# A change to a kernel

A Trainium2 kernel in raw Bass. Each change is traced through the code before it is run; then its result is given, and at the end why.

## The kernel

This version passes the check below. Parts that the changes do not touch are left out, as marked.

~~~python
from contextlib import ExitStack
import numpy as np
import concourse.bass as bass
from concourse import mybir
ALU = mybir.AluOpType
ACT = mybir.ActivationFunctionType
F32 = mybir.dt.float32
I32 = mybir.dt.int32
AX_X = mybir.AxisListType.X
P = 128
EPS = 1e-5
ALPHA = 0.2
# ... lines 13 to 15 left out
STEPS = {
    "tensor": [
        ("b_res", 1), ("b_bcast", 1), ("q_ffn2", 2), ("b_pturn", 1), ("q_scatter", 2), ("b_att", 1),
        ("m_xbc_a", 3), ("a_turn", 0), ("m_xbc_b", 3), ("m_da", 3), ("g_turn", 2), ("a_mlp1.0", 0),
        ("g_proj", 2), ("a_mlp1.1", 0), ("g_bcast", 2), ("m_cum_col", 3), ("a_fc.0", 0), ("a_fc.1", 0),
        ("a_bcast", 0), ("m_cb", 3), ("g_pturn", 2), ("q_route", 1), ("m_xrow", 3), ("g_att", 2),
        ("a_att.0", 0), ("a_att.1", 0), ("q_gather", 1), ("q_ffn1.0", 1), ("m_y.0", 3), ("m_y.1", 3),
        ("a_uturn", 0), ("q_ffn1.1", 1), ("m_yturn", 3), ("a_mlp2", 0), ("m_out", 3), ("m_turn", 2),
        ("b_proj", 0), ("m_z", 2),
    ],
    "scalar": [
        ("b_proj", 1), ("m_z", 3), ("m_dt_exp", 3), ("b_exp", 1), ("b_pturn", 1), ("b_att", 1), ("b_elu_b", 1),
        ("a_turn", 0), ("m_xbc_a", 3), ("m_xbc_b", 3), ("g_turn", 2), ("g_proj", 2), ("a_mlp1", 0),
        ("m_silu", 3), ("g_exp", 2), ("g_pturn", 2), ("a_factors", 0), ("q_route", 1), ("a_fcol", 0),
        ("m_xrow", 3), ("m_decay.0", 3), ("g_att", 2), ("a_att", 0), ("q_gather", 1), ("m_decay.1", 3),
        ("a_elu_b", 0), ("m_yturn", 3), ("q_gelu_a", 1), ("m_gated", 3), ("a_mlp2", 0), ("m_turn", 2),
        ("q_gelu_c", 1),
    ],
    "vector": [
        ("q_ffn2", 2), ("b_proj", 1), ("a_stats", 0), ("b_mask", 1), ("b_lrelu", 1), ("b_max", 1),
        ("q_scatter", 2), ("m_gate", 3), ("b_pturn", 1), ("q_x2", 2), ("g_stats", 2), ("a_norm", 0),
# ... lines 37 to 50 stand in the diff
        ("a_load", 0), ("m_spread", 3), ("a_residual", 0), ("m_store", 3),
    ],
}
def log1p_coefficients(degree):
    nodes = (1 + np.cos(np.pi * (np.arange(64) + 0.5) / 64)) / 18
    root = np.sqrt(nodes)
    return [float(c) for c in np.polynomial.polynomial.polyfit(nodes, np.arctanh(root) / root, degree)]
def gnn_ffn_mamba_kernel(nc, x, adj, mlp1_w, mlp1_b, mlp2_w, mlp2_b, W_fc, a_fc, W_hand, a_hand,
                         wr, br, w1, b1, w2, b2, gW, ga, W_in, conv_w, conv_b, dt_bias, A_log, D_skip,
                         norm_w, W_out, W_lin, b_lin, out):
    B, N, D = x.shape
    H = mlp1_w.shape[1]
    F = w1.shape[1]
    DI = W_out.shape[0]
    NH = D_skip.shape[0]
    HD = DI // NH
    DS = (conv_w.shape[0] - DI) // 2
    TAPS = conv_w.shape[1]
    U = N // P
    KD = D // P
    KH = H // P
    KF = F // P
    KI = DI // P
    KX = KI + 1
    TOPK = max(1, int(0.5 * N)) - 1
    PAD = TAPS - 1
# ... lines 77 to 80 left out
    with ExitStack() as ctx:
        def sb(name, shape, dt=F32):
            return ctx.enter_context(nc.sbuf_tensor(name, shape, dt))
# ... lines 84 to 100 left out
        w_in = sb("w_in", [P, KD, W_in.shape[1]])
        w_conv = sb("w_conv", [P, KX, TAPS])
        c_conv = sb("c_conv", [P, KX])
# ... lines 104 to 112 left out
        earlier = sb("earlier", [P, U, N])
# ... lines 114 to 172 left out
        rank = sb("rank", [P, U])
        pick = sb("pick", [P, U, P])
        pickT = sb("pickT", [P, N])
        selT = sb("selT", [P, KD, P])
        ga_ = sb("ga_", [P, KF, P])
        gsq = sb("gsq", [P, KF, P])
# ... lines 179 to 185 stand in the diff
        bT = sb("bT", [DS, N])
        cT = sb("cT", [DS, N])
        dt_raw = sb("dt_raw", [P, U * NH])
        dt_a = sb("dt_a", [P, U * NH])
        dt_e = sb("dt_e", [P, U * NH])
        dt_p = sb("dt_p", [P, U * NH])
# ... lines 192 to 196 left out
        cumcol = sb("cumcol", [P, U, NH])
        cumB = sb("cumB", [P, NH, N])
        dec0 = sb("dec0", [P, NH, N])
        dec1 = sb("dec1", [P, NH, P])
# ... lines 201 to 215 left out
        M0, M1, M2 = bank("M0"), bank("M1"), bank("M2")
        def two(b):
            return b[:, :].rearrange("p (u n) -> p u n", u=2)
        def rows1(half, u, extra=0):
            return (A0, A1)[u][:, 0:D + extra] if half == 0 else A2[:, u * D:(u + 1) * D]
        NAMES = """a_stats a_rstd a_xn a_xT_ps a_xT  q_stats q_rstd q_xn
            g_stats g_rstd g_xn g_xT_ps g_xT  m_stats m_rstd m_xn m_xT_ps m_xT
            o1_ps o1_ready h1_ps h1_a h1_b f1_ready fb_ps top_ready gcol_ready
            arg_ready args_ready fac_ready bd_ready low_ready p1_ready y1_ps r1_ready e1_ready e1m_ready
            e1x_ready u1_ready u1T_ps z1_ready o2_ps o2_ready x1_ready
            b_h_ps b_hp b_fc b_fb_ps b_sc b_lr b_nmax b_pr b_pT_ps b_pT b_rr b_y_ps b_ea b_eb b_ec b_ue
            res_ps v1_ready
            g_h_ps g_hp g_fc g_fb_ps g_sc g_lr g_nmax g_pr g_pT_ps g_pT g_rr g_y_ps g_ea g_eb g_ue
            wsum_ready w_ps wrow_ready wcol_ready counts_ready rank_ready pick_ready sel_ps sel_ready
            up_ps ga_ready gsq_ready gpl_ready gq_ready gt_ready gl_ready yff_ps yff_ready sc_ps xs_ready
# ... lines 231 to 237 stand in the diff
        x0_loaded = sem("x0_loaded")
        cum_stored = sem("cum_stored")
        cum_spread = sem("cum_spread")
        out_stored = sem("out_stored")
# ... lines 242 to 248 stand in the diff
        a_gat_b = yg
        w_out_s = dec0[:, 0:KI, 0:D]
        w_outT = dec0[:, KI:KI + KD + 2, 0:D]
        w_lin_s = ygT[:, 0:KD, 0:D]
        a_log_s = dt_a[:, 0:NH]
        with nc.Block() as setup:
# ... lines 255 to 259 left out
            loads.append((adj_i.bitcast(I32), adj.rearrange("(u p) n -> p u n", p=P)))
# ... lines 261 to 274 left out
            loads.append((w_conv[:], conv_w.rearrange("(k p) t -> p k t", p=P)))
# ... lines 276 to 285 left out
            loads.append((c_conv[:], col(conv_b, KX)))
# ... lines 287 to 295 left out
            def _(sp):
                with nc.allow_non_contiguous_dma("parameters, once"):
                    for dst, src in loads:
                        sp.dma_start(dst, src).then_inc(LD, 16)
# ... lines 300 to 326 left out
            def _(v):
# ... lines 328 to 335 left out
                done(nc.vector.tensor_scalar(adj_f, adj_i.bitcast(I32), 0, None, ALU.is_gt))
                settle()
                done(nc.vector.tensor_scalar(mask0[:], adj_f, -1.0, NEG, ALU.add, ALU.mult))
                settle()
                done(nc.vector.tensor_reduce(rs["g"][:], adj_f, AX_X, ALU.add))
# ... lines 341 to 345 left out
                for u in range(U):
                    done(nc.vector.tensor_scalar(mask1[:, u, :], mask0[:, u, :], nmax["g"][:, u:u + 1], None, ALU.add))
# ... lines 348 to 365 left out
                for m in range(KD):
                    v.wait_ge(PEs, m + 1)
                    done(nc.vector.tensor_copy(w_outT[:, 2 * m:2 * m + 2, :].rearrange("p a n -> p (a n)"),
                                               (A0, A1)[m][:, :]))
                v.wait_ge(PEs, KD + 1)
                for t in range(KI):
# ... lines 372 to 378 stand in the diff
                act.wait_ge(LD, 16 * len(loads))
                nc.scalar.activation(dt_e[:, 0:NH], a_log_s, ACT.Exp).then_inc(AC, 1)
            @setup.tensor
            def _(pe):
                pe.wait_ge(LD, 16 * len(loads))
                pe.wait_ge(PL, 3)
# ... lines 385 to 391 left out
                for t in range(KI):
                    for m in range(KD):
                        last = nc.tensor.matmul((M0, M1)[t // 2][:, (t % 2) * D:(t % 2 + 1) * D],
# ... lines 395 to 397 left out
        def turns(eng, name, steps):
# ... lines 399 to 401 left out
            def turn(t):
                for step, lag in order:
                    b = t - lag
                    if not (isinstance(b, int) and not 1 <= b <= B):
# ... lines 406 to 412 left out
        def parts(name, step, count):
            return {f"{name}.{i}": lambda b, i=i: step(b, i) for i in range(count)}
        def nth(b, per, i):
            return b * per - (per - i)
        def before(eng, semaphore, b):
            if not (isinstance(b, int) and b < 2):
                eng.wait_ge(semaphore, b - 1)
        block = ctx.enter_context(nc.Block())
        @block.sync
        def _(sp):
            def a_load(b):
                before(sp, S["a_xn"], b)
                sp.dma_start(x_in[:], x[b - 1].rearrange("(u p) d -> p u d", p=P)).then_inc(x_loaded, 16)
            def a_residual(b):
                before(sp, S["x1_ready"], b)
                sp.dma_start(x0[:], x[b - 1].rearrange("(u p) d -> p u d", p=P)).then_inc(x0_loaded, 16)
            def m_spread(b):
# ... lines 430 to 432 left out
                sp.dma_start(cumB[:], cum_dram.partition_broadcast(P)).then_inc(cum_spread, 16)
# ... lines 434 to 440 left out
        def _(pool):
# ... lines 442 to 444 left out
            def gate(semaphore, b, part=0):
                after(semaphore, b)
                c = GATES.setdefault((semaphore.name, part), len(GATES))
                nc.gpsimd.tensor_tensor(gate_cols[:, c:c + 1], ones[:, 0:1], ones[:, 0:1], ALU.add)
            def rstd_of(k):
                def step(b):
                    after(S[f"{k}_stats"], nth(b, 2, 2))
                    nc.gpsimd.tensor_tensor(var[k][:], mv[k][:, :, 1], epsilon[:], ALU.add).then_inc(S[f"{k}_rstd"], 1)
                    after(S[f"{k}_rstd"], nth(b, 2, 1))
                    nc.gpsimd.tensor_tensor(rstd[k][:], var[k][:], power[:], ALU.pow).then_inc(S[f"{k}_rstd"], 1)
                return step
            def a_elu_a(b):
                gate(S["e1_ready"], b)
                nc.gpsimd.tensor_scalar(e1m[:], e1[:], 1.0, None, ALU.min).then_inc(S["e1m_ready"], 1)
            def clip(k):
                def step(b):
                    gate(S[f"{k}_ea"], b)
                    nc.gpsimd.tensor_scalar(eb[k][:], ea[k][:], 1.0, None, ALU.min).then_inc(S[f"{k}_eb"], 1)
                return step
            def q_turn(b):
                if not (isinstance(b, int) and b < 2):
                    gate(S["x2_ready"], b - 1)
                after(S["q_xn"], b)
                nc.gpsimd.tensor_tensor(xs[:], x1[:], xn["q"][:], ALU.add).then_inc(S["xs_ready"], 1)
            def q_gelu_b(b):
                gate(S["gsq_ready"], b)
                nc.gpsimd.tensor_scalar(gpl[:], gsq[:], GELU_CUBE, 1.0, ALU.mult, ALU.add).then_inc(S["gpl_ready"], 1)
            def m_turn(b):
                if not (isinstance(b, int) and b < 2):
                    gate(out_stored, 16 * (b - 1))
                after(S["m_xn"], b)
                nc.gpsimd.tensor_tensor(x3b[:], x3[:], c_lin[:, None, :].to_broadcast([P, U, D]),
                                        ALU.add).then_inc(S["x3b_ready"], 1)
            def m_dt(b):
                after(S["dt_copied"], b)
                nc.gpsimd.tensor_tensor(dt_a[:], dt_raw[:], c_dt[:, :, :].rearrange("p u h -> p (u h)"),
                                        ALU.add).then_inc(S["dt_a_ready"], 1)
            CHAIN = 13
            def m_dt_log(b):
                gate(S["dt_e_ready"], b)
                w = dt_w
                links = [
                    lambda: nc.gpsimd.tensor_tensor(w[0][:], dt_e[:], twos[:], ALU.add),
# ... lines 488 to 491 left out
                    lambda: nc.gpsimd.tensor_tensor(w[5][:], w[4][:], log_c[:, 3, :], ALU.add),
                    lambda: nc.gpsimd.tensor_tensor(w[6][:], w[5][:], w[3][:], ALU.mult),
                    lambda: nc.gpsimd.tensor_tensor(w[7][:], w[6][:], log_c[:, 2, :], ALU.add),
                    lambda: nc.gpsimd.tensor_tensor(w[8][:], w[7][:], w[3][:], ALU.mult),
                    lambda: nc.gpsimd.tensor_tensor(w[9][:], w[8][:], log_c[:, 1, :], ALU.add),
                    lambda: nc.gpsimd.tensor_tensor(w[10][:], w[9][:], w[3][:], ALU.mult),
                    lambda: nc.gpsimd.tensor_tensor(w[11][:], w[10][:], log_c[:, 0, :], ALU.add),
# ... lines 499 to 501 left out
                for i, link in enumerate(links):
                    if i:
                        pool.wait_ge(S["dt_chain"], nth(b, CHAIN, i))
                    link().then_inc(S["dt_chain"], 1)
                after(S["dt_chain"], b * CHAIN)
                nc.gpsimd.tensor_tensor(dt[:, :, :].rearrange("p u h -> p (u h)"), w[12][:], dt_p[:],
                                        ALU.add).then_inc(S["dt_ready"], 1)
            def m_da(b):
# ... lines 510 to 523 stand in the diff
                nc.gpsimd.tensor_tensor(xdt[:, :, :].rearrange("p u (h d) -> p (u h) d", h=NH), heads,
                                        dt8[:, :, :].rearrange("p u h -> p (u h)")[:, :, None]
                                        .to_broadcast([P, U * NH, HD]), ALU.mult).then_inc(S["xdt_ready"], 1)
                after(S["xdt_ready"], b)
                for u in range(U):
                    last = nc.gpsimd.tensor_tensor(xr[:, u, :].rearrange("p (h d) -> p h d", h=NH),
                                                   xr[:, u, :].rearrange("p (h d) -> p h d", h=NH),
                                                   d_row[:, :, None].to_broadcast([P, NH, HD]), ALU.mult)
                last.then_inc(S["dx_ready"], 1)
            def m_rms(b):
                gate(S["ss_ready"], b)
                nc.gpsimd.tensor_scalar(ms[:], ss[:], 1.0 / DI, 4.0 * EPS, ALU.mult, ALU.add)\
                    .then_inc(S["rms_ready"], 1)
                after(S["rms_ready"], nth(b, 2, 1))
                nc.gpsimd.tensor_tensor(rms[:], ms[:], power[:], ALU.pow).then_inc(S["rms_ready"], 1)
# ... lines 539 to 545 stand in the diff
            def evac_T(k, src):
                def step(b):
                    act.wait_ge(S[f"{k}_xT_ps"], b)
                    nc.scalar.copy(xT[k][:], two(src)).then_inc(S[f"{k}_xT"], 1)
                return step
            def a_mlp1(b):
                for ps, i, m0 in ((A1, 1, 0), (A2, 2, 2)):
                    act.wait_ge(S["o1_ps"], nth(b, 2, i))
                    for m in (m0, m0 + 1):
                        last = nc.scalar.activation(o1T[:, m, :], ps[:, (m - m0) * N:(m - m0 + 1) * N], ACT.Relu,
                                                    bias=c_mlp1[:, m:m + 1])
                last.then_inc(S["o1_ready"], 1)
            def a_fcol(b):
                act.wait_ge(S["f1_ready"], b)
                for u in range(U):
                    last = nc.scalar.activation(h1[:, u, 0, 0:D], (A0, A1)[u][:, 0:D], ACT.Identity, bias=1.0)
                last.then_inc(S["h1_a"], 1)
            def a_factors(b):
                act.wait_ge(S["gcol_ready"], b)
                nc.scalar.activation(bcol[:], gcol[:], ACT.Exp)
                nc.scalar.activation(dcol[:], gcol[:], ACT.Exp, scale=ALPHA).then_inc(S["bd_ready"], 1)
                act.wait_ge(S["args_ready"], b)
                nc.scalar.activation(fac[:], args[:], ACT.Exp).then_inc(S["fac_ready"], 1)
                act.wait_ge(S["fac_ready"], b)
                act.wait_ge(S["bd_ready"], b)
                for u in range(U):
                    last = nc.scalar.activation(low[:, u, :], fac[:, 1, :], ACT.Copy, scale=dcol[:, u:u + 1])
                last.then_inc(S["low_ready"], 1)
            def a_att(b):
                act.wait_ge(S["r1_ready"], b)
                for half in range(H // D):
                    act.wait_ge(S["y1_ps"], nth(b, 2, half + 1))
                    for u in range(U):
                        last = nc.scalar.activation(e1[:, u, half * D:(half + 1) * D], rows1(half, u), ACT.Exp,
                                                    bias=-1.0, scale=r1[:, u:u + 1])
                last.then_inc(S["e1_ready"], 1)
            def a_elu_b(b):
                act.wait_ge(S["e1m_ready"], b)
                nc.scalar.activation(e1x[:], e1m[:], ACT.Exp, bias=-1.0).then_inc(S["e1x_ready"], 1)
            def a_mlp2(b):
                act.wait_ge(S["o2_ps"], b)
                for m in range(KD):
                    last = nc.scalar.activation(o2T[:, m, :], A1[:, m * N:(m + 1) * N], ACT.Relu,
                                                bias=c_mlp2[:, m:m + 1])
                last.then_inc(S["o2_ready"], 1)
            def proj(k, banks):
                def step(b):
                    act.wait_ge(S[f"{k}_fc"], b)
                    for u in range(U):
                        last = nc.scalar.activation(hp[k][:, u, :], banks[u][:, 0:D], ACT.Identity, bias=1.0)
                    last.then_inc(S[f"{k}_hp"], 1)
                return step
            def softmax(k):
                def step(b):
                    act.wait_ge(S[f"{k}_nmax"], b)
                    for u in range(U):
                        last = nc.scalar.activation(pr[k][:, u, :], lr[k][:, u, :], ACT.Exp,
                                                    bias=nmax[k][:, u:u + 1], accum_out=rs[k][:, u:u + 1])
                    last.then_inc(S[f"{k}_pr"], 1)
                return step
            def pturn(k, ps):
                def step(b):
                    act.wait_ge(S[f"{k}_pT_ps"], b)
                    nc.scalar.copy(pT[k][:], two(ps)).then_inc(S[f"{k}_pT"], 1)
                return step
            def elu_exp(k, ps):
                def step(b):
                    act.wait_ge(S[f"{k}_y_ps"], b)
                    act.wait_ge(S[f"{k}_rr"], b)
                    for u in range(U):
                        last = nc.scalar.activation(ea[k][:, u, :], two(ps)[:, u, :], ACT.Exp, bias=-1.0,
                                                    scale=rr[k][:, u:u + 1])
                    last.then_inc(S[f"{k}_ea"], 1)
                return step
            def b_elu_b(b):
                act.wait_ge(S["b_eb"], b)
                nc.scalar.activation(ec[:], eb["b"][:], ACT.Exp, bias=-1.0).then_inc(S["b_ec"], 1)
            def q_route(b):
                act.wait_ge(S["w_ps"], b)
                nc.scalar.activation(wrow[:], Q0[:, 0:N], ACT.Identity, bias=c_route[:, 0:1])\
                    .then_inc(S["wrow_ready"], 1)
            def q_gather(b):
                act.wait_ge(S["sel_ps"], b)
                nc.scalar.copy(pickT[:], Q0[:, 0:N])
                nc.scalar.copy(selT[:], Q0[:, N:].rearrange("p (k r) -> p k r", k=KD)).then_inc(S["sel_ready"], 1)
            def q_gelu_a(b):
                act.wait_ge(S["ga_ready"], b)
                nc.scalar.activation(gsq[:], ga_[:], ACT.Square).then_inc(S["gsq_ready"], 1)
# ... lines 634 to 647 stand in the diff
                act.wait_ge(S["dt_abs"], b)
                nc.scalar.activation(dt_p[:], dt_a[:], ACT.Relu)
                nc.scalar.activation(dt_e[:], dt_w[13][:], ACT.Exp, scale=-1.0).then_inc(S["dt_e_ready"], 1)
            def m_silu(b):
                act.wait_ge(S["conv"], nth(b, 3, 3))
                before(act, S["ss_ready"], b)
                nc.scalar.activation(th[:], acc[:], ACT.Tanh, scale=0.5).then_inc(S["th_ready"], 1)
            def m_z(b):
                for u in range(U):
                    act.wait_ge(S["z_ps"], nth(b, 3, u + 1))
                    last = nc.scalar.copy(dt_raw[:, u * NH:(u + 1) * NH], (M1, M0)[u][:, D:D + NH])
                    if u == U - 1:
                        last.then_inc(S["dt_copied"], 1)
                    nc.scalar.activation(tz[:, u, 0:D], (M1, M0)[u][:, 0:D], ACT.Tanh, scale=0.5)\
                        .then_inc(S["tz_ready"], 1)
                act.wait_ge(S["z_ps"], nth(b, 3, 3))
                nc.scalar.activation(tz[:, :, D:], two(M2), ACT.Tanh, scale=0.5).then_inc(S["tz_ready"], 1)
            def m_xrow(b):
                for u in range(U):
                    act.wait_ge(S["xr_ps"], nth(b, 2, u + 1))
# ... lines 668 to 676 stand in the diff
                    last = nc.scalar.activation(ysq[:, u, :], yg[:, u, :], ACT.Square, accum_out=ss[:, u:u + 1])
                last.then_inc(S["ss_ready"], 1)
            def m_yturn(b):
                for i, ps in ((1, M0), (2, M1)):
                    act.wait_ge(S["yT_ps"], nth(b, 2, i))
                    last = nc.scalar.copy(ygT[:, 2 * i - 2:2 * i, :], two(ps))
                last.then_inc(S["yT_ready"], 1)
            turns(nc.scalar, "scalar", dict(
                a_turn=evac_T("a", A0), g_turn=evac_T("g", Q0), m_turn=evac_T("m", M0),
                a_mlp1=a_mlp1, a_fcol=a_fcol, a_factors=a_factors, a_att=a_att, a_elu_b=a_elu_b, a_mlp2=a_mlp2,
                b_proj=proj("b", (A0, A2)), g_proj=proj("g", (Q0, Q1)),
                b_exp=softmax("b"), g_exp=softmax("g"), b_pturn=pturn("b", A2), g_pturn=pturn("g", Q1),
# ... lines 689 to 691 left out
                **parts("m_decay", m_decay, 2), m_xrow=m_xrow, m_gated=m_gated, m_yturn=m_yturn))
        @block.vector
        def _(v):
            def stats(k, src, ready):
                def step(b):
                    v.wait_ge(*((x_loaded, 16 * b) if ready is None else (S[ready], b)))
                    for u in range(U):
                        last = nc.vector.bn_stats(bn[k][:, u, :], src[:, u, :])
                    last.then_inc(S[f"{k}_stats"], 1)
                    v.wait_ge(S[f"{k}_stats"], nth(b, 2, 1))
# ... lines 702 to 706 left out
            def norm(k, src):
                def step(b):
                    v.wait_ge(S[f"{k}_rstd"], nth(b, 2, 2))
                    for u in range(U):
                        last = nc.vector.tensor_scalar(xn[k][:, u, :], src[:, u, :], mv[k][:, u, 0:1],
                                                       rstd[k][:, u:u + 1], ALU.subtract, ALU.mult)
                    last.then_inc(S[f"{k}_xn"], 1)
                return step
            def a_fc(b):
                v.wait_ge(S["h1_ps"], nth(b, 2, 1))
                nc.vector.tensor_scalar(h1[:, :, 1, 0:D], two(A2), 1.0, None, ALU.add).then_inc(S["h1_b"], 1)
            def a_fcol(b):
                v.wait_ge(S["h1_ps"], nth(b, 2, 2))
# ... lines 720 to 722 left out
            def a_maxima(b):
# ... lines 724 to 726 left out
                nc.vector.tensor_scalar(arg[:], A2[:, 0:N], top[:, 0:1], 1.0 - ALPHA, ALU.add, ALU.mult)\
                    .then_inc(S["arg_ready"], 1)
                nc.vector.tensor_scalar(gcol[:], f1[:, :, 1], top[:, 0:1], None, ALU.subtract)\
# ... lines 730 to 734 left out
            def a_probs(b):
# ... lines 736 to 740 left out
            def a_att(b):
                v.wait_ge(S["y1_ps"], nth(b, 2, 1))
# ... lines 743 to 745 left out
            def a_elu_c(b):
# ... lines 747 to 754 left out
            def a_uturn(b):
                for i, ps, c in ((1, A2, 0), (2, A0, 2)):
                    v.wait_ge(S["u1T_ps"], nth(b, 2, i))
                    last = nc.vector.scalar_tensor_tensor(out=z1T[:, c:c + 2, :].rearrange("p c n -> p (c n)"), in0=ps[:, :],
                                                   scalar=-1.0, in1=o1T[:, c:c + 2, :].rearrange("p c n -> p (c n)"),
                                                          op0=ALU.add, op1=ALU.add)
# ... lines 761 to 768 left out
            def mask(k, ps, m):
                def step(b):
                    v.wait_ge(S[f"{k}_fb_ps"], b)
                    for u in range(U):
                        last = nc.vector.scalar_tensor_tensor(out=sc[k][:, u, :], in0=m[:, u, :],
                                                              scalar=fc[k][:, u, 0:1], in1=ps[:, N:2 * N],
                                                              op0=ALU.add, op1=ALU.add)
# ... lines 776 to 794 left out
            def elu_max(k, ps, e, ready):
                def step(b):
                    v.wait_ge(S[ready], b)
                    for u in range(U):
                        last = nc.vector.scalar_tensor_tensor(out=ue[k][:, u, :], in0=two(ps)[:, u, :],
# ... lines 800 to 803 left out
            def b_x1(b):
                v.wait_ge(S["b_ue"], b)
                v.wait_ge(S["res_ps"], b)
                nc.vector.scalar_tensor_tensor(out=v1[:, :, :].rearrange("p u d -> p (u d)"), in0=A1[:, :], scalar=-1.0,
                                               in1=ue["b"][:, :, :].rearrange("p u d -> p (u d)"), op0=ALU.add,
                                               op1=ALU.add).then_inc(S["v1_ready"], 1)
                v.wait_ge(S["v1_ready"], b)
                v.wait_ge(x0_loaded, 16 * b)
                before(v, S["xs_ready"], b)
                nc.vector.scalar_tensor_tensor(out=x1[:], in0=v1[:], scalar=0.0, in1=x0[:], op0=ALU.max, op1=ALU.add)\
                    .then_inc(S["x1_ready"], 1)
            def g_x3(b):
                v.wait_ge(S["g_ue"], b)
                before(v, S["x3b_ready"], b)
                nc.vector.scalar_tensor_tensor(out=x3[:], in0=ue["g"][:], scalar=-1.0, in1=x2[:], op0=ALU.add,
                                               op1=ALU.add).then_inc(S["x3_ready"], 1)
# ... lines 820 to 826 left out
            def q_route_col(b):
# ... lines 828 to 833 left out
            def q_rank(b):
                v.wait_ge(S["wcol_ready"], b)
                spare = gsq[:, :, :].rearrange("p (a c) r -> p a (c r)", a=4)
                for u in range(U):
                    nc.vector.tensor_scalar(spare[:, 2 * u, :], wrow[:], wcol[:, u:u + 1], None,
                                            ALU.is_gt, ALU.add, accum_out=above[:, u:u + 1])
# ... lines 840 to 845 left out
                nc.vector.tensor_tensor(rank[:], above[:], ties[:], ALU.add).then_inc(S["rank_ready"], 1)
# ... lines 847 to 850 left out
            def q_gelu_a(b):
                for i, ps, k in ((1, Q0, 0), (2, Q1, KF // 2)):
                    v.wait_ge(S["up_ps"], nth(b, 2, i))
                    last = nc.vector.tensor_tensor(ga_[:, k:k + KF // 2, :], ps[:, :].rearrange("p (k r) -> p k r", r=P),
                                                   c_up[:, k:k + KF // 2, None].to_broadcast([P, KF // 2, P]), ALU.add)
# ... lines 856 to 859 left out
            def q_ffn2(b):
                v.wait_ge(S["gt_ready"], b)
                nc.vector.scalar_tensor_tensor(out=gl[:], in0=gt[:], scalar=1.0, in1=ga_[:], op0=ALU.add, op1=ALU.mult)\
                    .then_inc(S["gl_ready"], 1)
            def q_scatter(b):
                v.wait_ge(S["yff_ps"], b)
                nc.vector.tensor_tensor(yff[:], Q0[:, 0:D], c_down[:], ALU.add).then_inc(S["yff_ready"], 1)
            def q_x2(b):
                v.wait_ge(S["sc_ps"], b)
                v.wait_ge(S["xs_ready"], b)
                for u in range(U):
                    last = nc.vector.scalar_tensor_tensor(out=x2[:, u, :], in0=two(Q1)[:, u, :], scalar=wcol[:, u:u + 1],
# ... lines 872 to 886 stand in the diff
                c = acc
                nc.vector.scalar_tensor_tensor(out=xc[:, 0:KI, :], in0=th[:, 0:KI, :], scalar=1.0, in1=c[:, 0:KI, :],
                                               op0=ALU.add, op1=ALU.mult)
                nc.vector.scalar_tensor_tensor(out=bT[:], in0=th[0:DS, KI, :], scalar=1.0, in1=c[0:DS, KI, :],
                                               op0=ALU.add, op1=ALU.mult)
                nc.vector.scalar_tensor_tensor(out=cT[:], in0=th[DS:, KI, :], scalar=1.0, in1=c[DS:, KI, :],
# ... lines 893 to 904 stand in the diff
            def m_gate(b):
                for i, (cols, z) in enumerate(((tz[:, 0, 0:D], M1[:, 0:D]), (tz[:, 1, 0:D], M0[:, 0:D]),
                                               (tz[:, :, D:], two(M2)))):
                    v.wait_ge(S["tz_ready"], nth(b, 3, i + 1))
# ... lines 909 to 927 stand in the diff
                nc.vector.tensor_tensor(xr[:, u, :], (M1, M2)[u][:, :], xr[:, u, :], ALU.add)\
                    .then_inc(S["ysum"], 1)
                v.wait_ge(S["ysum"], nth(b, 2, u + 1))
                nc.vector.tensor_tensor(yg[:, u, :], xr[:, u, :], gz[:, u, :], ALU.mult)\
                    .then_inc(S["yg_ready"], 1)
            def m_out(b):
                v.wait_ge(S["out_ps"], b)
                v.wait_ge(S["rms_ready"], nth(b, 2, 2))
                v.wait_ge(S["x3b_ready"], b)
                for u in range(U):
                    last = nc.vector.scalar_tensor_tensor(out=x4[:, u, :], in0=two(M2)[:, u, :], scalar=rms[:, u:u + 1],
                                                          in1=x3b[:, u, :], op0=ALU.mult, op1=ALU.add)
                last.then_inc(S["x4_ready"], 1)
            turns(nc.vector, "vector", dict(
                a_stats=stats("a", x_in, None), q_stats=stats("q", x1, "x1_ready"),
                g_stats=stats("g", x2, "x2_ready"), m_stats=stats("m", x3, "x3_ready"),
                a_norm=norm("a", x_in), q_norm=norm("q", x1), g_norm=norm("g", x2), m_norm=norm("m", x3),
                a_fc=a_fc, a_fcol=a_fcol, a_maxima=a_maxima, a_probs=a_probs, a_att=a_att, a_elu_c=a_elu_c,
                a_uturn=a_uturn, b_proj=fcol("b", (A0, A2)), g_proj=fcol("g", (Q0, Q1)), b_mask=mask("b", A0, mask0),
                g_mask=mask("g", Q0, mask1), b_lrelu=lrelu("b"), g_lrelu=lrelu("g"),
                b_max=rowmax("b"), g_max=rowmax("g"), b_pturn=rowsum("b"),
                g_pturn=rowsum("g"), b_elu_c=elu_max("b", A2, ec, "b_ec"), g_elu_b=elu_max("g", Q1, eb["g"], "g_eb"),
                b_x1=b_x1, g_x3=g_x3, q_route=q_route, q_route_col=q_route_col, q_rank=q_rank,
# ... lines 951 to 957 stand in the diff
            def spread_column(row, column):
                return nc.tensor.transpose(row, column.to_broadcast([P, P]), ident[:])
            def turn_rows(k, ps, freed=None):
                def step(b):
                    pe.wait_ge(S[f"{k}_xn"], b)
                    if freed is not None:
                        before(pe, S[freed], b)
                    for c in range(KD):
                        for u in range(U):
                            last = nc.tensor.transpose(ps[:, c * N + u * P:c * N + (u + 1) * P],
# ... lines 968 to 970 left out
            def a_mlp1(b, i):
                pe.wait_ge(S["a_xT"], b)
                before(pe, S[("v1_ready", "b_ue")[i]], b)
                ps, m0 = ((A1, 0), (A2, 2))[i]
                for m in (m0, m0 + 1):
                    for k in range(KD):
                        last = nc.tensor.matmul(ps[:, (m - m0) * N:(m - m0 + 1) * N],
# ... lines 978 to 996 left out
            def a_att(b, half):
# ... lines 998 to 1005 left out
            def a_uturn(b):
                pe.wait_ge(S["u1_ready"], b)
                for ps, c0 in ((A2, 0), (A0, 2)):
                    for c in (c0, c0 + 1):
                        for u in range(U):
                            last = nc.tensor.transpose(ps[:, (c - c0) * N + u * P:(c - c0) * N + (u + 1) * P],
# ... lines 1012 to 1020 left out
            def proj(k, ready, src, w, banks):
                def step(b):
                    pe.wait_ge(S[ready], b)
                    for u in range(U):
                        for c in range(KD):
                            last = nc.tensor.matmul(banks[u][:, 0:D + 2], src[:, c, u * P:(u + 1) * P], w[:, c, :],
# ... lines 1027 to 1029 left out
            def bcast(k, ps):
                def step(b):
                    pe.wait_ge(S[f"{k}_hp"], b)
                    for u in range(U):
                        last = spread_column(ps[:, N + u * P:N + (u + 1) * P], fc[k][:, u, 1:2])
# ... lines 1035 to 1043 left out
            def pturn(k, ps):
                def step(b):
                    pe.wait_ge(S[f"{k}_pr"], b)
                    for j in range(U):
                        for u in range(U):
                            last = nc.tensor.transpose(ps[:, j * N + u * P:j * N + (u + 1) * P],
# ... lines 1050 to 1052 left out
            def att(k, ps):
                def step(b):
                    pe.wait_ge(S[f"{k}_pT"], b)
                    pe.wait_ge(S[f"{k}_hp"], b)
                    for u in range(U):
                        for j in range(U):
                            last = nc.tensor.matmul(ps[:, u * D:(u + 1) * D], pT[k][:, j, u * P:(u + 1) * P],
# ... lines 1060 to 1062 left out
            def q_route(b):
                pe.wait_ge(S["wsum_ready"], b)
                before(pe, S["g_sc"], b)
# ... lines 1066 to 1077 left out
            def q_ffn1(b, i):
                pe.wait_ge(S["sel_ready"], b)
                if i:
                    before(pe, S["g_ue"], b)
                ps, m0 = ((Q0, 0), (Q1, KF // 2))[i]
                for m in range(m0, m0 + KF // 2):
                    for c in range(KD):
                        last = nc.tensor.matmul(ps[:, (m - m0) * P:(m - m0 + 1) * P], w_up[:, c, m * P:(m + 1) * P],
# ... lines 1086 to 1098 left out
            def xbc_tile(ps, at, k):
                for c in range(KD):
                    last = nc.tensor.matmul(ps[:, at:at + N], w_in[:, c, X0 + k * P:X0 + (k + 1) * P], xT["m"][:, c, :],
                                            start=(c == 0), stop=(c == KD - 1))
                return last
            def m_xbc_a(b):
                pe.wait_ge(S["gz_ready"], nth(b, 3, 1))
                xbc_tile(M1, N, 4).then_inc(S["xbc_ps"], 1)
                pe.wait_ge(S["gz_ready"], nth(b, 3, 3))
                xbc_tile(M2, 0, 0)
                xbc_tile(M2, N, 1).then_inc(S["xbc_ps"], 1)
            def m_xbc_b(b):
                xbc_tile(M0, 0, 2)
                xbc_tile(M0, N, 3).then_inc(S["xbc_ps"], 1)
            def m_z(b):
                pe.wait_ge(S["m_xT"], b)
                for u in range(U):
                    for c in range(KD):
                        last = nc.tensor.matmul((M1, M0)[u][:, 0:D + NH], xT["m"][:, c, u * P:(u + 1) * P],
                                                w_in[:, c, Z0:Z0 + D + NH], start=(c == 0), stop=(c == KD - 1))
                    last.then_inc(S["z_ps"], 1)
                before(pe, S["x4_ready"], b)
                for u in range(U):
                    for c in range(KD):
                        last = nc.tensor.matmul(M2[:, u * D:(u + 1) * D], xT["m"][:, c, u * P:(u + 1) * P],
                                                w_in[:, c, Z1:Z1 + DI - D], start=(c == 0), stop=(c == KD - 1))
# ... lines 1125 to 1131 stand in the diff
            def m_cum_col(b):
                pe.wait_ge(S["cumT_ready"], b)
                for u in range(U):
                    last = nc.tensor.transpose(M1[:, u * P:(u + 1) * P], cumT[:, u * P:(u + 1) * P], ident[:])
                last.then_inc(S["cumc_ps"], 1)
            def m_cb(b):
                pe.wait_ge(S["xc_ready"], b)
                pe.wait_ge(S["cumcol_ready"], b)
                nc.tensor.matmul(M1[:, 0:N], bT[:, 0:P], cT[:, :], start=True, stop=True)
                nc.tensor.matmul(M1[:, N:N + P], bT[:, P:], cT[:, P:], start=True, stop=True).then_inc(S["cb_ps"], 1)
# ... lines 1142 to 1148 stand in the diff
                    last.then_inc(S["xr_ps"], 1)
            def m_y(b, u):
                pe.wait_ge(S["mix_ready"], nth(b, 2, u + 1))
                pe.wait_ge(S["xdt_ready"], b)
                for h in range(NH):
                    for s in range(u + 1):
                        lhsT = dec0[:, h, u * P:(u + 1) * P] if s == 0 else dec1[:, h, :]
                        last = nc.tensor.matmul((M1, M2)[u][:, h * HD:(h + 1) * HD], lhsT,
                                                xdt[:, s, h * HD:(h + 1) * HD], start=(s == 0), stop=(s == u))
                last.then_inc(S["y_ps"], 1)
            def m_yturn(b):
                pe.wait_ge(S["yg_ready"], nth(b, 2, 2))
                for ps, c0 in ((M0, 0), (M1, 2)):
                    for c in (c0, c0 + 1):
                        for u in range(U):
                            last = nc.tensor.transpose(ps[:, (c - c0) * N + u * P:(c - c0) * N + (u + 1) * P],
                                                       yg[:, u, c * P:(c + 1) * P], ident[:])
                    last.then_inc(S["yT_ps"], 1)
            def m_out(b):
                pe.wait_ge(S["yT_ready"], b)
                for u in range(U):
                    for c in range(KI):
                        last = nc.tensor.matmul(M2[:, u * D:(u + 1) * D], ygT[:, c, u * P:(u + 1) * P], w_comb[:, c, :],
                                                start=(c == 0), stop=(c == KI - 1))
                last.then_inc(S["out_ps"], 1)
            turns(nc.tensor, "tensor", dict(
                a_turn=turn_rows("a", A0, "b_sc"), g_turn=turn_rows("g", Q0),
                m_turn=turn_rows("m", M0, "yT_ready"), **parts("a_mlp1", a_mlp1, 2), **parts("a_fc", a_fc, 2),
                a_bcast=a_bcast, **parts("a_att", a_att, H // D), a_uturn=a_uturn,
                a_mlp2=a_mlp2, b_proj=proj("b", "o2_ready", o2T, w_hand, (A0, A2)),
                g_proj=proj("g", "g_xT", xT["g"], w_gat, (Q0, Q1)), b_res=b_res, b_bcast=bcast("b", A0),
                g_bcast=bcast("g", Q0), b_pturn=pturn("b", A2), g_pturn=pturn("g", Q1), b_att=att("b", A2),
                g_att=att("g", Q1), q_route=q_route, q_gather=q_gather, **parts("q_ffn1", q_ffn1, 2),
                q_ffn2=q_ffn2, q_scatter=q_scatter, m_xbc_a=m_xbc_a, m_xbc_b=m_xbc_b, m_z=m_z, m_da=m_da,
                m_cum_col=m_cum_col, m_cb=m_cb, m_xrow=m_xrow, **parts("m_y", m_y, U), m_yturn=m_yturn, m_out=m_out))
# ... lines 1184 to 1187 left out
def kernel(**inputs):
# ... lines 1189 to 1194 left out
    for name in _INS:
        a = _np.ascontiguousarray(inputs[name])
        arrays[f"in_{name}"] = a
        args.append(nc.dram_tensor(f"in_{name}", a.shape, _mybir.dt.from_np(a.dtype), kind="ExternalInput").ap())
    args.append(nc.dram_tensor("out_0", inputs["x"].shape, F32, kind="ExternalOutput").ap())
# ... lines 1200 to 1202 left out
~~~

## The check

Each version is built for the chip and then run in the instruction-level simulator with its race detector on. The run must end, and the outputs must be finite and agree with the reference within bounds. A version can fail by a data race, a semaphore race, a deadlock, NaN or inf, wrong values, a read of memory that it has not written, or a refusal by the build. The simulator fills memory that was never written with NaN and refuses most reads of bytes that still belong to an earlier tile.

## Change 1, to the kernel above

~~~diff
--- before.py
+++ after.py
@@ -37,14 +37,14 @@
         ("b_elu_c", 1), ("g_norm", 2), ("b_x1", 1), ("m_scan", 3), ("q_stats", 1), ("m_conv_b.0", 3),
         ("g_proj", 2), ("m_conv_b.1", 3), ("g_mask", 2), ("m_conv_b.2", 3), ("g_lrelu", 2), ("q_norm", 1),
         ("a_fc", 0), ("m_cum_col", 3), ("g_max", 2), ("m_silu", 3), ("a_fcol", 0), ("q_route", 1),
-        ("g_pturn", 2), ("a_maxima", 0), ("m_decay.0", 3), ("a_probs", 0), ("q_route_col", 1), ("m_cb", 3),
-        ("q_rank", 1), ("a_att", 0), ("m_decay.1", 3), ("m_mix.0", 3), ("m_mix.1", 3), ("a_elu_c", 0),
+        ("g_pturn", 2), ("a_maxima", 0), ("a_probs", 0), ("q_route_col", 1), ("m_cb", 3),
+        ("q_rank", 1), ("a_att", 0), ("m_mix.0", 3), ("m_mix.1", 3), ("a_elu_c", 0),
         ("g_elu_b", 2), ("m_y.0", 3), ("m_y.1", 3), ("a_uturn", 0), ("g_x3", 2), ("m_stats", 2),
         ("q_gelu_a", 1), ("m_norm", 2), ("q_gelu_b", 1), ("m_out", 3),
     ],
     "gpsimd": [
         ("m_dt", 3), ("a_norm", 0), ("m_dt_log", 3), ("b_elu_a", 1), ("g_norm", 2), ("m_da", 3),
-        ("m_conv_a", 3), ("q_norm", 1), ("q_turn", 1), ("m_xrow", 3), ("a_elu_a", 0), ("g_elu_a", 2),
+        ("q_norm", 1), ("q_turn", 1), ("m_xrow", 3), ("a_elu_a", 0), ("g_elu_a", 2),
         ("m_turn", 3), ("m_norm", 2), ("q_gelu_b", 1), ("m_rms", 3),
     ],
     "sync": [
@@ -179,7 +179,7 @@
         gpl = gq = gt = gl = gsq
         yff = sb("yff", [P, D])
         xs = sb("xs", [P, U, D])
-        xbc = sb("xbc", [P, KX, PAD + N])
+        bc_in = sb("bc_in", [P, PAD + N])
         acc = sb("acc", [P, KX, N])
         th = sb("th", [P, KX, N])
         xc = acc
@@ -231,7 +231,7 @@
             x2_ready x3_ready
             xbc_ps xbc_ready acc_ready conv th_ready xc_ready
             dt_copied dt_a_ready dt_abs dt_e_ready dt_chain dt_ready dA_ps cumT_ready cumc_ps cumcol_ready
-            cb_ps cb_ready z_ps tz_ready gz_ready xr_ps xr_ready xdt_ready dx_ready decarg_ready dec_ready mix_ready
+            cb_ps cb_ready z_ps tz_ready gz_ready xr_ps xr_ready xdt_ready dx_ready dec0_ready dec1_ready mix_ready
             y_ps ysum yg_ready ss_ready da_ready rms_ready yT_ps yT_ready out_ps x3b_ready x4_ready"""
         S = {name: sem(name) for name in NAMES.split()}
         x_loaded = sem("x_loaded")
@@ -242,7 +242,7 @@
         consts = sem("consts")
         setup_sem = [sem(f"setup{i}") for i in range(5)]
         DV, PL, PEs, AC, LD = setup_sem
-        adj_i = xbc[:, 0:2, 0:N]
+        adj_i = acc[:, 0:2, :]
         adj_f = th[:, 0:2, :]
         a_fc_b = e1
         a_hand_b = u1
@@ -372,7 +372,7 @@
                     done(nc.vector.tensor_scalar(w_comb[:, t, :], (M0, M1)[t // 2][:, (t % 2) * D:(t % 2 + 1) * D],
                                                  n_col[:, t:t + 1], None, ALU.mult))
                 settle()
-                nc.vector.memset(xbc[:, :, 0:PAD], 0.0).then_inc(consts, 1)
+                nc.vector.memset(bc_in[:, 0:PAD], 0.0).then_inc(consts, 1)
             DV_TURNED = 2 + 3 + U + 2 * (KH + KD + KD) + 2 + 1 + U + KD
             @setup.scalar
             def _(act):
@@ -510,14 +510,6 @@
                 after(S["dt_ready"], b)
                 nc.gpsimd.tensor_tensor(dA[:], dt[:], a_row[:], ALU.mult)
                 nc.gpsimd.tensor_scalar(dt8[:], dt[:], 0.125, None, ALU.mult).then_inc(S["da_ready"], 1)
-            def m_conv_a(b):
-                for c, i in ((4, 1), (0, 2), (2, 3)):
-                    gate(S["xbc_ready"], nth(b, 3, i), i)
-                    for k in range(c, min(c + 2, KX)):
-                        last = nc.gpsimd.tensor_scalar(acc[:, k, :], xbc[:, k, PAD:PAD + N],
-                                                       w_conv[:, k, PAD:PAD + 1], c_conv[:, k:k + 1],
-                                                       ALU.mult, ALU.add)
-                last.then_inc(S["acc_ready"], 1)
             def m_xrow(b):
                 after(S["xr_ready"], b)
                 heads = xr[:, :, :].rearrange("p u (h d) -> p (u h) d", h=NH)
@@ -539,7 +531,7 @@
             turns(nc.gpsimd, "gpsimd", dict(
                 a_norm=rstd_of("a"), q_norm=rstd_of("q"), g_norm=rstd_of("g"), m_norm=rstd_of("m"),
                 a_elu_a=a_elu_a, b_elu_a=clip("b"), g_elu_a=clip("g"), q_turn=q_turn, q_gelu_b=q_gelu_b,
-                m_turn=m_turn, m_dt=m_dt, m_dt_log=m_dt_log, m_da=m_da, m_conv_a=m_conv_a, m_xrow=m_xrow,
+                m_turn=m_turn, m_dt=m_dt, m_dt_log=m_dt_log, m_da=m_da, m_xrow=m_xrow,
                 m_rms=m_rms))
         @block.scalar
         def _(act):
@@ -634,14 +626,23 @@
             def q_gelu_c(b):
                 act.wait_ge(S["gq_ready"], b)
                 nc.scalar.activation(gt[:], gq[:], ACT.Tanh, scale=GELU_SCALE).then_inc(S["gt_ready"], 1)
+            def first_tap(k, src):
+                return nc.scalar.activation(acc[:, k, :], src, ACT.Identity, bias=c_conv[:, k:k + 1],
+                                            scale=w_conv[:, k, PAD:PAD + 1])
             def m_xbc_a(b):
+                before(act, S["xc_ready"], b)
                 act.wait_ge(S["xbc_ps"], nth(b, 3, 1))
-                nc.scalar.copy(xbc[:, 4, PAD:], M1[:, N:2 * N]).then_inc(S["xbc_ready"], 1)
+                nc.scalar.copy(bc_in[:, PAD:], M1[:, N:2 * N]).then_inc(S["xbc_ready"], 1)
+                first_tap(4, M1[:, N:2 * N]).then_inc(S["acc_ready"], 1)
+                if not (isinstance(b, int) and b < 2):
+                    act.wait_ge(S["xr_ps"], nth(b, 2, 2))
                 act.wait_ge(S["xbc_ps"], nth(b, 3, 2))
-                nc.scalar.copy(xbc[:, 0:2, PAD:], two(M2)).then_inc(S["xbc_ready"], 1)
+                first_tap(0, M2[:, 0:N])
+                first_tap(1, M2[:, N:]).then_inc(S["acc_ready"], 1)
             def m_xbc_b(b):
                 act.wait_ge(S["xbc_ps"], nth(b, 3, 3))
-                nc.scalar.copy(xbc[:, 2:4, PAD:], two(M0)).then_inc(S["xbc_ready"], 1)
+                first_tap(2, M0[:, 0:N])
+                first_tap(3, M0[:, N:]).then_inc(S["acc_ready"], 1)
             def m_dt_exp(b):
                 act.wait_ge(S["dt_a_ready"], b)
                 nc.scalar.activation(dt_w[13][:], dt_a[:], ACT.Abs).then_inc(S["dt_abs"], 1)
@@ -668,9 +669,14 @@
                     last = nc.scalar.copy(xr[:, u, :], (M2, M0)[u][:, :])
                 last.then_inc(S["xr_ready"], 1)
             def m_decay(b, i):
-                act.wait_ge(S["decarg_ready"], nth(b, 2, i + 1))
-                dec = (dec0, dec1)[i]
-                nc.scalar.activation(dec[:], dec[:], ACT.Exp).then_inc(S["dec_ready"], 1)
+                act.wait_ge(S["cumcol_ready"], b)
+                act.wait_ge(cum_spread, 16 * b)
+                if not (isinstance(b, int) and b < 2):
+                    act.wait_ge(S["y_ps"], nth(b, 2, 2))
+                dec, columns = ((dec0, cumB), (dec1, cumB[:, :, P:]))[i]
+                for h in range(NH):
+                    last = nc.scalar.activation(dec[:, h, :], columns[:, h, :], ACT.Exp, bias=cumcol[:, i, h:h + 1])
+                last.then_inc(S[("dec0_ready", "dec1_ready")[i]], 1)
             def m_gated(b):
                 for u in range(U):
                     act.wait_ge(S["yg_ready"], nth(b, 2, u + 1))
@@ -872,15 +878,19 @@
                                                           in1=xs[:, u, :], op0=ALU.mult, op1=ALU.add)
                 last.then_inc(S["x2_ready"], 1)
             def m_conv_b(b, i):
-                if i == 0:
-                    v.wait_ge(S["acc_ready"], b)
-                else:
+                if i:
                     v.wait_ge(S["conv"], nth(b, 3, i))
                 tap = PAD - 1 - i
-                for k in range(KX):
-                    last = nc.vector.scalar_tensor_tensor(out=acc[:, k, :], in0=xbc[:, k, tap:tap + N],
-                                                          scalar=w_conv[:, k, tap:tap + 1], in1=acc[:, k, :],
-                                                          op0=ALU.mult, op1=ALU.add)
+                late = PAD - tap
+                for part, tiles in ((1, ((4, None),)), (2, ((0, M2[:, 0:N]), (1, M2[:, N:]))),
+                                    (3, ((2, M0[:, 0:N]), (3, M0[:, N:])))):
+                    if i == 0:
+                        v.wait_ge(S["acc_ready"], nth(b, 3, part))
+                    for k, ps in tiles:
+                        src = bc_in[:, tap + late:tap + N] if ps is None else ps[:, 0:N - late]
+                        last = nc.vector.scalar_tensor_tensor(out=acc[:, k, late:], in0=src,
+                                                              scalar=w_conv[:, k, tap:tap + 1], in1=acc[:, k, late:],
+                                                              op0=ALU.mult, op1=ALU.add)
                 last.then_inc(S["conv"], 1)
             def m_silu(b):
                 v.wait_ge(S["th_ready"], b)
@@ -893,12 +903,13 @@
                                                op0=ALU.add, op1=ALU.mult).then_inc(S["xc_ready"], 1)
             def m_scan(b):
                 v.wait_ge(S["dA_ps"], b)
+                before(v, S["dec1_ready"], b)
                 nc.vector.tensor_tensor_scan(cumT[0:NH, :], ones[0:NH, :], M1[0:NH, 0:N], 0.0, ALU.mult, ALU.add)\
                     .then_inc(S["cumT_ready"], 1)
             def m_cum_col(b):
                 v.wait_ge(S["cumc_ps"], b)
-                nc.vector.tensor_copy(cumcol[:], M1[:, 0:U * P].rearrange("p (u h) -> p u h", u=U)[:, :, 0:NH])\
-                    .then_inc(S["cumcol_ready"], 1)
+                nc.vector.tensor_scalar(cumcol[:], M1[:, 0:U * P].rearrange("p (u h) -> p u h", u=U)[:, :, 0:NH], -1.0,
+                                        None, ALU.mult).then_inc(S["cumcol_ready"], 1)
             def m_cb(b):
                 v.wait_ge(S["cb_ps"], b)
                 nc.vector.tensor_tensor(cb[:], M1[:, 0:N + P], causal[:], ALU.mult).then_inc(S["cb_ready"], 1)
@@ -909,19 +920,12 @@
                     nc.vector.scalar_tensor_tensor(out=cols, in0=cols, scalar=1.0, in1=z, op0=ALU.add,
                                                    op1=ALU.mult).then_inc(S["gz_ready"], 1)
             def m_mix(b, i):
-                v.wait_ge(S["dec_ready"], nth(b, 2, i + 1))
+                v.wait_ge(S[("dec0_ready", "dec1_ready")[i]], b)
                 v.wait_ge(S["cb_ready"], b)
                 dec, c_b = ((dec0, cb[:, None, 0:N]), (dec1, cb[:, None, N:]))[i]
-                nc.vector.tensor_tensor(dec[:], dec[:], c_b.to_broadcast([P, NH, c_b.shape[-1]]), ALU.mult)\
+                nc.vector.scalar_tensor_tensor(out=dec[:], in0=dec[:], scalar=1.0,
+                                               in1=c_b.to_broadcast([P, NH, c_b.shape[-1]]), op0=ALU.min, op1=ALU.mult)\
                     .then_inc(S["mix_ready"], 1)
-            def m_decay(b, i):
-                v.wait_ge(S["cumcol_ready"], b)
-                v.wait_ge(cum_spread, 16 * b)
-                dec, columns = ((dec0, cumB), (dec1, cumB[:, :, P:]))[i]
-                for h in range(NH):
-                    last = nc.vector.tensor_scalar(dec[:, h, :], columns[:, h, :], cumcol[:, i, h:h + 1], 0.0,
-                                                   ALU.subtract, ALU.min)
-                last.then_inc(S["decarg_ready"], 1)
             def m_y(b, u):
                 v.wait_ge(S["dx_ready"], b)
                 v.wait_ge(S["y_ps"], nth(b, 2, u + 1))
@@ -951,7 +955,7 @@
                 q_gelu_a=q_gelu_a, q_gelu_b=q_gelu_b,
                 q_ffn2=q_ffn2, q_scatter=q_scatter, q_x2=q_x2, **parts("m_conv_b", m_conv_b, PAD), m_silu=m_silu,
                 m_scan=m_scan,
-                m_cum_col=m_cum_col, m_cb=m_cb, m_gate=m_gate, **parts("m_decay", m_decay, 2),
+                m_cum_col=m_cum_col, m_cb=m_cb, m_gate=m_gate,
                 **parts("m_mix", m_mix, 2), **parts("m_y", m_y, U), m_out=m_out))
         @block.tensor
         def _(pe):
@@ -1125,7 +1129,7 @@
                 last.then_inc(S["z_ps"], 1)
             def m_da(b):
                 pe.wait_ge(S["da_ready"], b)
-                pe.wait_ge(S["xbc_ready"], nth(b, 3, 1))
+                pe.wait_ge(S["xbc_ready"], b)
                 for u in range(U):
                     last = nc.tensor.transpose(M1[0:NH, u * P:(u + 1) * P], dA[:, u, :], ident[:])
                 last.then_inc(S["dA_ps"], 1)
@@ -1142,7 +1146,6 @@
             def m_xrow(b):
                 pe.wait_ge(S["xc_ready"], b)
                 for u in range(U):
-                    pe.wait_ge(S["xbc_ready"], nth(b, 3, u + 2))
                     for c in range(KI):
                         last = nc.tensor.transpose((M2, M0)[u][:, c * P:(c + 1) * P], xc[:, c, u * P:(u + 1) * P],
                                                    ident[:])
~~~

### Trace

1. The hunks, in the diff's order.
- Step lists: `m_decay.0` and `m_decay.1` leave "vector", and `m_conv_a` leaves "gpsimd". Both decay parts remain in "scalar".
- `xbc` becomes `bc_in` [P, PAD + N].
- `decarg_ready` and `dec_ready` become `dec0_ready` and `dec1_ready`.
- `adj_i` moves to `acc[:, 0:2, :]`, and the setup memset goes to `bc_in[:, 0:PAD]`.
- Pool `m_conv_a` and its table entry are removed.
- Scalar `first_tap` writes `acc` from M1, M2 and M0. New waits use `xc_ready` and `xr_ps`.
- Scalar `m_decay` computes Exp of `cumB` with bias `cumcol`. It has a new wait on `y_ps`.
- Vector `m_conv_b` reads PSUM, with `acc_ready` counted three per batch.
- `m_scan` waits on `dec1_ready`, `cumcol` is negated, and `m_mix` clamps with min. Vector `m_decay` is removed.
- PE `m_da` waits `xbc_ready` at `b`, and `m_xrow` drops its `xbc_ready` waits.

2. Shapes. `two` and `rows1` fit N = D = 256 with U = 2. A bank holds 512 fp32. M1[:, N:2 * N] is one half of a bank, and M2 and M0 each carry two tiles. `PAD` is TAPS - 1, and `parts("m_conv_b", m_conv_b, PAD)` shows conv counted three times per batch, so PAD = 3. KI = 4 and KX = 5.

3. Setup alias. Does `adj_i` in `acc` hold written data? The load list fills `adj_i.bitcast(I32)` and the vector setup reads it into `adj_f`, which is in `th`. `acc` and `th` are separate. `acc` is not used until the main block, after `nc.Block() as setup`. Its shape [P, 2, N] matches the old view. The lead of `bc_in` is memset, and the copy fills `bc_in[:, PAD:]`. Every byte is written before it is read.

4. Conv arithmetic. For i = 0, tap = 2 and late = 1. The source for tile 4 is `bc_in[:, 3:2+N]`, length N - 1, and `acc[:, k, 1:]` is also N - 1. The PSUM source is `ps[:, 0:N - 1]`. For i = 2, tap = 0 and late = 3, giving N - 3 on both sides. Output n receives input n - late, so the causal convolution is kept. Each VectorE instruction has only one tensor input in PSUM, and the scalar is a [P, 1] column. Legal.

5. Counts for `acc_ready`. Per batch there is one increment after tile 4, one after tile 1 and one after tile 3. The vector waits are 3b-2, 3b-1 and 3b. For b = 1 these are 1, 2, 3, and for b = 3 they are 7, 8, 9. They agree. Later taps wait on `conv` at `nth(b, 3, i)`, so tap 1 of batch 1 waits for 1 and tap 2 waits for 2.

6. PSUM bank M1. Scalar runs `nc.scalar.copy(bc_in[:, PAD:], M1[:, N:2 * N]).then_inc(S["xbc_ready"], 1)` and then `first_tap(4, M1[:, N:2 * N])`. PE waits `pe.wait_ge(S["xbc_ready"], b)` and transposes into `M1[0:NH, ...]`. Does anything order the second Scalar read before that write? The increment is on the copy, not on the tap. `da_ready` comes from the Pool chain, whose printed Scalar sources `dt_copied`, `dt_e_ready` and `b_ea` precede `m_xbc_a` in the scalar list. No printed edge covers the tap. The columns differ but the bank and quadrant 0 are shared, and the Trainium skill's PSUM page names that a collision. Whether they meet depends on timing: the tap directly follows the copy, while the Pool chain has CHAIN = 13 links. This stays open as a possible race.

7. The new wait in `m_xbc_a`. It is `act.wait_ge(S["xr_ps"], nth(b, 2, 2))`, under a guard that skips b = 1. `nth` returns `b * per - (per - i)`, so the target is 2b - 0 = 2b. Who supplies it? PE `m_xrow` ends each u with `last.then_inc(S["xr_ps"], 1)`, two per batch. After batch 1 the value is 2, and after batch 2 it is 4. Scalar's own `m_xrow(b)` uses `nth(b, 2, u + 1)`, 2b for u = 1, which confirms that 2b means the current batch.

8. For b = 2, Scalar waits for `xr_ps` >= 4 before `first_tap(0, ...)`. Could PE reach 4 without it? PE `m_xrow(2)` begins with `pe.wait_ge(S["xc_ready"], b)`. `xc_ready` 2 comes from vector `m_silu(2)`, which waits `th_ready` 2. That comes from Scalar `m_silu(2)`, which waits `conv` at 6 and stands later on the blocked queue. `conv` itself needs `acc_ready` 5 and 6, which come from the taps behind the wait. The cycle is Scalar tap, acc, conv, th, xc, `xr_ps`, Scalar tap. At b = 1 the guard skips it, so the first batch proceeds.

9. Is b < 2 the only case? B is not printed, but the `b < 2` guards, the symbolic b and the four-stage lags serve several batches. With B at 2 or more the cycle closes, and a symbolic b also takes the wait with 2b.

10. The new wait in Scalar `m_decay`. `act.wait_ge(S["y_ps"], nth(b, 2, 2))` is again 2b. `y_ps` rises twice per batch in PE `m_y`, which waits `mix_ready` at 2b-1. Vector `m_mix(b, 0)` waits `dec0_ready` at b, which this very step produces. For b = 2 the target is 4 while only 2 exist. It is a second cycle of the same kind, behind the first.

11. Decay values. exp(cum_t - cum_s) may be large for t < s, and `op0=ALU.min` with 1.0 caps it before the product with `cb`. An infinite intermediate would be capped to 1. The negated `cumcol` as bias matches the old subtraction. Size is not decidable from the print.

12. Remaining edges. `m_scan` waits `dec1_ready` at b-1, so the vector side reaches batch b's cumT only after Scalar has read `cumB` of b-1. `m_xrow` on PE is covered through `xc_ready`, which follows `conv`, so all reads of M2 and M0 are over. `before(act, S["xc_ready"], b)` uses b-1 and holds no cycle. The hidden lines of `m_spread` are not judged.

13. Weighing. The M1 tap read against the PE transpose is unordered from batch 1, but a conflict there depends on timing or on how strictly the detector treats disjoint columns of one bank. The `xr_ps` wait at 2b blocks Scalar in batch 2 on every schedule, and the `y_ps` wait repeats the fault. The forecast is a hang in the second batch, with a bank conflict on M1 as the main alternative.

Verdict before the run: it deadlocks (chance of passing: 3 in 100).

### Result

The version failed with a data race.

~~~text
PsumBankConflict: PSUM bank conflict (core 0): PE WRITE(M1) and the earlier Activation READ(M1) both use PSUM bank 6, partitions 0-31, and nothing orders them: the earlier instruction is Activation instruction #112 and engine PE is only synchronized with Activation instructions through #111.
Prior Instruction I-941 : ACT Activation out=[dt.float32@acc_set+1024:[[1280, 128], [1, 256]]] in=[dt.float32@M1_set+256:[[512, 128], [1, 256]], dt.float32@c_conv_set+4:[[5, 128], [1, 1]], dt.float32@w_conv_set+19:[[20, 128], [1, 1]], 0] func=ActivationFunctionType.Identity  update:S[acc_ready]++1
Current Instruction I-2885 :  PE Matmult wait:S[xbc_ready]>=1 out=[dt.float32@M1_set:[[512, 8], [1, 128]]] in=[dt.float32@ident_set:[[128, 128], [1, 128]], dt.float32@dA_set:[[16, 128], [1, 8]]] start_tensor_calc=True stop_tensor_calc=True is_transpose=True tile_size=(128, 32) tile_position=(0, 0) 
~~~

## Trying a fix

Step 6 found this race: PE's I-2885 waits for `xbc_ready` 1, hence Activation #111, the copy; I-941, #112, is `first_tap(4)`, which still reads `M1`, bank 6. `m_da` must wait for `acc_ready` 3b-2. Steps 8 and 10's waits of 2b need 2b-2.

~~~diff
--- before.py
+++ after.py
@@ -636,5 +636,5 @@
                 first_tap(4, M1[:, N:2 * N]).then_inc(S["acc_ready"], 1)
                 if not (isinstance(b, int) and b < 2):
-                    act.wait_ge(S["xr_ps"], nth(b, 2, 2))
+                    act.wait_ge(S["xr_ps"], nth(b, 2, 0))
                 act.wait_ge(S["xbc_ps"], nth(b, 3, 2))
                 first_tap(0, M2[:, 0:N])
@@ -673,5 +673,5 @@
                 act.wait_ge(cum_spread, 16 * b)
                 if not (isinstance(b, int) and b < 2):
-                    act.wait_ge(S["y_ps"], nth(b, 2, 2))
+                    act.wait_ge(S["y_ps"], nth(b, 2, 0))
                 dec, columns = ((dec0, cumB), (dec1, cumB[:, :, P:]))[i]
                 for h in range(NH):
@@ -1131,4 +1131,5 @@
                 pe.wait_ge(S["da_ready"], b)
                 pe.wait_ge(S["xbc_ready"], b)
+                pe.wait_ge(S["acc_ready"], nth(b, 3, 1))
                 for u in range(U):
                     last = nc.tensor.transpose(M1[0:NH, u * P:(u + 1) * P], dA[:, u, :], ident[:])
~~~

The first `acc_ready` increment of a batch sits on the tap that reads `M1` and precedes the `xr_ps` wait, so PE gains an order without a cycle. With `nth(b, 2, 0)` the two Scalar waits ask only for the previous batch's transposes and products, which protect `acc` and `dec0`/`dec1`. The remaining risks are an edge that `m_conv_a` supplied unseen, the left-out `m_spread` lines, and an infinite Exp before the min. A pass is the likelier result. Chance of passing: 82 in 100.

The patched version produced NaN or inf.

~~~text
NonfiniteError: dt.float32@cumB_set:[[2048, 128], [1, 256]]_acted has 8128 nonfinite elements, 24.8046875%
~~~

### A second try, on top of the first

The bank conflict is gone, and the values now reach a fault that it hid; step 11 asked about it but trusted the clamp. The message counts 8128 nonfinite elements, 128 * 127 / 2, in an activated `cumB` view of [128, 256]: the triangle t < s, where the cumulative sum at t exceeds that at s and Exp overflows. The old Vector code applied `ALU.min` with 0.0 before Exp; the change clamps at 1.0 in `m_mix`, after it. A repair has to bound the argument first. Scalar can keep the work: Relu with scale -1.0 and a positive `cumcol` as bias gives max(cum_s - cum_t, 0), and Exp with scale -1.0 follows. The negation of `cumcol` must go, and a semaphore must order Exp after Relu. Both parts share this code.

~~~diff
--- before.py
+++ after.py
@@ -232,5 +232,5 @@
             xbc_ps xbc_ready acc_ready conv th_ready xc_ready
             dt_copied dt_a_ready dt_abs dt_e_ready dt_chain dt_ready dA_ps cumT_ready cumc_ps cumcol_ready
-            cb_ps cb_ready z_ps tz_ready gz_ready xr_ps xr_ready xdt_ready dx_ready dec0_ready dec1_ready mix_ready
+            cb_ps cb_ready z_ps tz_ready gz_ready xr_ps xr_ready xdt_ready dx_ready decarg_ready dec0_ready dec1_ready mix_ready
             y_ps ysum yg_ready ss_ready da_ready rms_ready yT_ps yT_ready out_ps x3b_ready x4_ready"""
         S = {name: sem(name) for name in NAMES.split()}
@@ -676,6 +676,10 @@
                 dec, columns = ((dec0, cumB), (dec1, cumB[:, :, P:]))[i]
                 for h in range(NH):
-                    last = nc.scalar.activation(dec[:, h, :], columns[:, h, :], ACT.Exp, bias=cumcol[:, i, h:h + 1])
-                last.then_inc(S[("dec0_ready", "dec1_ready")[i]], 1)
+                    last = nc.scalar.activation(dec[:, h, :], columns[:, h, :], ACT.Relu, bias=cumcol[:, i, h:h + 1],
+                                                scale=-1.0)
+                last.then_inc(S["decarg_ready"], 1)
+                act.wait_ge(S["decarg_ready"], nth(b, 2, i + 1))
+                nc.scalar.activation(dec[:], dec[:], ACT.Exp, scale=-1.0)\
+                    .then_inc(S[("dec0_ready", "dec1_ready")[i]], 1)
             def m_gated(b):
                 for u in range(U):
@@ -909,6 +913,6 @@
             def m_cum_col(b):
                 v.wait_ge(S["cumc_ps"], b)
-                nc.vector.tensor_scalar(cumcol[:], M1[:, 0:U * P].rearrange("p (u h) -> p u h", u=U)[:, :, 0:NH], -1.0,
-                                        None, ALU.mult).then_inc(S["cumcol_ready"], 1)
+                nc.vector.tensor_copy(cumcol[:], M1[:, 0:U * P].rearrange("p (u h) -> p u h", u=U)[:, :, 0:NH])\
+                    .then_inc(S["cumcol_ready"], 1)
             def m_cb(b):
                 v.wait_ge(S["cb_ps"], b)
~~~

Exp now receives only arguments at or below zero, so it cannot overflow, and its results equal those of the old subtract, min and Exp. `decarg_ready` rises once per part, two per batch, matching `nth(b, 2, i + 1)`. The increment stands before its wait on the same engine, so no cycle forms. One more semaphore is needed. The `min` in `m_mix` becomes harmless. What remains is an ordering fault in a later batch that the nonfinite value hid. Chance of passing: 85 in 100.

The patched version passed the check.

The run passes: the tap's order, the previous-batch waits and the bounded Exp argument hold together, and the patched version was not run on a chip. The patch cures the faults. Neither 2b-2 wait was tested alone. It gives up the change's single Scalar pass from `cumB` to Exp: a Relu and a wait come first. In `m_da` the `xbc_ready` wait is now redundant, and so is the `min` in `m_mix`.

## Why change 1 failed

The rule is that an engine's last read of a bank must be ordered before another engine accesses that bank and quadrant, even at other columns. Where one increment alone gives that order, it must sit on, or come after, that last read. The Trainium skill's PSUM page makes bank × quadrant the unit to guard. Before the change the copy was Scalar's only read of that tile, and `m_conv_a` on Pool read `xbc` in SBUF.

The second rule is that an argument which can overflow Exp has to be bounded before Exp, because the check refuses the nonfinite result itself, whatever a later `op0=ALU.min` makes of it. Before the change Vector's `ALU.subtract, ALU.min` with 0.0 stood in front of Scalar's Exp.

A chip can be harmed by the first fault: the PSUM page reports an error status and wrong read data when such accesses overlap. Whether these two would overlap was not run. For the second fault no harm on a chip is shown: `min` with 1.0 makes 1.0 of an infinite Exp, which is what the old code's Exp of 0.0 gave there. Against that fault the second try removes the infinite intermediate that the check refuses, and the values after `m_mix` are meant to be the same.

The trace in hindsight. Step 6 found the pair, then left it open because "the tap directly follows the copy, while the Pool chain has CHAIN = 13 links". Likely timing is not an order. Step 13 then ranked "The `xr_ps` wait at 2b blocks Scalar in batch 2" above a pair that is unordered in batch 1. The `m_da` transpose of batch 1 comes before the new 2b waits of batch 2, and the guard skips those waits at b = 1. The forecast should therefore have been the PSUM bank conflict on M1, a data race.

The cycles in steps 7 to 10 recount correctly: 2b is 4 at b = 2, with only 2 supplied. No run showed them, since the first try changed both waits together with the first fault. In the patched version `nth(b, 2, 0)` gives 2b-2, which is 2 at b = 2, so neither cycle is there.

Step 11 saw that the Exp could be infinite and let the later cap answer for it. The first try's run showed that the size is reached and that the check stops at the Exp. The first try's forecast named this risk and still held a pass likelier.

To carry over. When a second PSUM read is added beside a read that carries the releasing increment, check that the increment follows the last read before another engine accesses that bank and quadrant, even at other columns, or that another wait orders the added read. Do not rank an unordered pair in the first batch below a hang that begins in the second, when both are in steps of the same lag. When a clamp moves from before Exp to after it, check whether the unclamped argument can overflow.
